# Layer-0 attention: per-row bias and weighting arithmetic moved from the Vector engine to GpSimd

A Trainium2 kernel in raw Bass, reviewed for correctness before it was run.

## The reference

~~~python
import numpy as np
import jax
import jax.numpy as jnp
def _softmax(x, axis=-1):
    return jax.nn.softmax(x, axis=axis)
def _gelu(x):
    return jax.nn.gelu(x, approximate=True)
def _silu(x):
    return jax.nn.silu(x)
def _sigmoid(x):
    return jax.nn.sigmoid(x)
def _layernorm(x, axis=-1, eps=1e-05):
    m = jnp.mean(x, axis=axis, keepdims=True)
    v = jnp.var(x, axis=axis, keepdims=True)
    return (x - m) / jnp.sqrt(v + eps)
def _scatter_add(tgt, idx, src, axis=0):
    return tgt.at[idx].add(src)
def _segment_sum(src, seg, n):
    return jax.ops.segment_sum(src, seg, n)
kernel_name = 'mk_gnn_preln_d4_gnn_r32_810ac8'
def setup_inputs(seed: int=0):
    np.random.seed(seed)
    _w = jnp.asarray
    def _rec_inputs():
        import jax
        import jax.numpy as jnp
        _gk = jax.random.key(seed)
        x = -0.0005121 + 1.001 * jax.random.normal(jax.random.fold_in(_gk, 1), (3125, 64), jnp.float32)
        _s = jax.random.randint(jax.random.fold_in(_gk, 2), (50000,), 0, 3125, jnp.int32)
        _d = jax.random.randint(jax.random.fold_in(_gk, 3), (50000,), 0, 3125, jnp.int32)
        _loop = jnp.arange(3125, dtype=jnp.int32)
        src = jnp.concatenate([_s, _d, _loop])
        dst = jnp.concatenate([_d, _s, _loop])
        _o = jnp.argsort(dst, stable=True)
        src = src[_o]
        dst = dst[_o]
        edge_attr_64 = 0.000241658 + 0.999772 * jax.random.normal(jax.random.fold_in(_gk, 12), (103125, 64), jnp.float32)
        edge_attr_8 = 0.000113954 + 0.49997 * jax.random.normal(jax.random.fold_in(_gk, 13), (103125, 8), jnp.float32)
        edge_weight = jax.random.uniform(jax.random.fold_in(_gk, 15), (103125,), jnp.float32, 0.0, 1.39999)
        return (x, src, dst, edge_attr_64, edge_attr_8, edge_weight)
    x, src, dst, edge_attr_64, edge_attr_8, edge_weight = _rec_inputs()
    def _L0_gnn_setup():
        import jax, jax.numpy as jnp
        import numpy as np
        NEG_SLOPE = 0.2
        LN_EPS = 1e-05
        key = jax.random.key(seed)
        k1, k2, k3, k4 = jax.random.split(key, 4)
        N, E, Din, Dout = (50000, 31250, 64, 64)
        h = jax.random.normal(k1, (N, Din), dtype=jnp.float32)
        edge_index = jax.random.randint(k2, (2, E), 0, N, dtype=jnp.int32)
        W = jax.random.normal(k3, (Dout, Din), dtype=jnp.float32) / np.sqrt(Din)
        a = jax.random.normal(k4, (1, 2 * Dout), dtype=jnp.float32) * 0.1
        ln_gamma = jnp.ones((Dout,), dtype=jnp.float32)
        ln_beta = jnp.zeros((Dout,), dtype=jnp.float32)
        return {'h': h, 'edge_index': edge_index, 'W': W, 'a': a, 'ln_gamma': ln_gamma, 'ln_beta': ln_beta}
    _L0_gnn_all = _L0_gnn_setup()
    _L0_gnn_in = {k: v for k, v in _L0_gnn_all.items() if k in ('W', 'a', 'ln_gamma', 'ln_beta')}
    del _L0_gnn_all
    def _L1_gnn_setup():
        import jax, jax.numpy as jnp
        import numpy as np
        N, K, D, S, B, H = (256, 16, 64, 8, 64, 4)
        E = N * K
        F = D * (1 + S)
        HID = 64
        def _mlp(x, W1, W2, W3):
            h = jax.nn.gelu(x @ W1)
            h = jax.nn.gelu(h @ W2)
            return h @ W3
        key = jax.random.key(seed)
        ks = jax.random.split(key, 12)
        def w(k, shape):
            return jax.random.normal(k, shape, jnp.float32) / np.sqrt(shape[0])
        node_feat = jax.random.normal(ks[0], (N, D), jnp.float32)
        edge_sh = jax.random.normal(ks[1], (E, S), jnp.float32) * 0.5
        edge_inv = jax.random.normal(ks[2], (E, B), jnp.float32)
        edge_weight_cutoff = jax.random.uniform(ks[3], (E,), jnp.float32, 0.05, 1.4)
        edge_src = jax.random.randint(ks[4], (E,), 0, N, jnp.int32)
        edge_dst = jnp.repeat(jnp.arange(N, dtype=jnp.int32), K)
        return {'node_feat': node_feat, 'edge_sh': edge_sh, 'edge_inv': edge_inv, 'edge_weight_cutoff': edge_weight_cutoff, 'Wk1': w(ks[5], (B, HID)), 'Wk2': w(ks[6], (HID, HID)), 'Wk3': w(ks[7], (HID, F)), 'Wv1': w(ks[8], (B, HID)), 'Wv2': w(ks[9], (HID, HID)), 'Wv3': w(ks[10], (HID, F)), 'W_logit': jax.random.normal(ks[11], (2 * D, H), jnp.float32) / np.sqrt(2 * D), 'W_out': jax.random.normal(jax.random.fold_in(key, 99), (F, D), jnp.float32) / np.sqrt(F), 'edge_src': edge_src, 'edge_dst': edge_dst}
    _L1_gnn_all = _L1_gnn_setup()
    _L1_gnn_in = {k: v for k, v in _L1_gnn_all.items() if k in ('Wk1', 'Wk2', 'Wk3', 'Wv1', 'Wv2', 'Wv3', 'W_logit', 'W_out')}
    del _L1_gnn_all
    def _L2_gnn_setup():
        import jax, jax.numpy as jnp
        import numpy as np
        N_NODES = 50000
        N_EDGES = 25000
        F_IN = 64
        CHANNELS = 64
        ATTN_SLOPE = 0.2
        OUT_SLOPE = 0.3
        key = jax.random.key(seed)
        ks = jax.random.split(key, 7)
        x = jax.random.normal(ks[0], (N_NODES, F_IN), dtype=jnp.float32)
        edge_src = jax.random.randint(ks[1], (N_EDGES,), 0, N_NODES, dtype=jnp.int64)
        edge_dst = jax.random.randint(ks[2], (N_EDGES,), 0, N_NODES, dtype=jnp.int64)
        W = jax.random.normal(ks[3], (F_IN, CHANNELS), dtype=jnp.float32) / np.sqrt(F_IN)
        a_src = jax.random.normal(ks[4], (CHANNELS,), dtype=jnp.float32) / np.sqrt(CHANNELS)
        a_dst = jax.random.normal(ks[5], (CHANNELS,), dtype=jnp.float32) / np.sqrt(CHANNELS)
        b = jnp.zeros((CHANNELS,), dtype=jnp.float32)
        return {'x': x, 'W': W, 'a_src': a_src, 'a_dst': a_dst, 'b': b, 'edge_src': edge_src, 'edge_dst': edge_dst}
    _L2_gnn_all = _L2_gnn_setup()
    _L2_gnn_in = {k: v for k, v in _L2_gnn_all.items() if k in ('W', 'a_src', 'a_dst', 'b')}
    del _L2_gnn_all
    def _L3_gnn_setup():
        import jax, jax.numpy as jnp
        import numpy as np
        N_NODES = 3125
        N_EDGES = 100000
        DIM = 64
        key = jax.random.key(seed)
        k1, k2, k3, k4 = jax.random.split(key, 4)
        features = jax.random.normal(k1, (N_NODES, DIM), dtype=jnp.float32)
        attn_w = jax.random.normal(k2, (2 * DIM,), dtype=jnp.float32) / np.sqrt(2 * DIM)
        src = jax.random.randint(k3, (N_EDGES,), 0, N_NODES, dtype=jnp.int32)
        dst = jax.random.randint(k4, (N_EDGES,), 0, N_NODES, dtype=jnp.int32)
        return {'features': features, 'attn_w': attn_w, 'src': src, 'dst': dst}
    _L3_gnn_all = _L3_gnn_setup()
    _L3_gnn_in = {k: v for k, v in _L3_gnn_all.items() if k in ('attn_w',)}
    del _L3_gnn_all
    return {'x': x, 'src': src, 'dst': dst, 'edge_attr_64': edge_attr_64, 'edge_attr_8': edge_attr_8, 'edge_weight': edge_weight, 'L0_gnn_W': _L0_gnn_in['W'], 'L0_gnn_a': _L0_gnn_in['a'], 'L0_gnn_ln_gamma': _L0_gnn_in['ln_gamma'], 'L0_gnn_ln_beta': _L0_gnn_in['ln_beta'], 'L1_gnn_Wk1': _L1_gnn_in['Wk1'], 'L1_gnn_Wk2': _L1_gnn_in['Wk2'], 'L1_gnn_Wk3': _L1_gnn_in['Wk3'], 'L1_gnn_Wv1': _L1_gnn_in['Wv1'], 'L1_gnn_Wv2': _L1_gnn_in['Wv2'], 'L1_gnn_Wv3': _L1_gnn_in['Wv3'], 'L1_gnn_W_logit': _L1_gnn_in['W_logit'], 'L1_gnn_W_out': _L1_gnn_in['W_out'], 'L2_gnn_W': _L2_gnn_in['W'], 'L2_gnn_a_src': _L2_gnn_in['a_src'], 'L2_gnn_a_dst': _L2_gnn_in['a_dst'], 'L2_gnn_b': _L2_gnn_in['b'], 'L3_gnn_attn_w': _L3_gnn_in['attn_w']}
def reference(x, src, dst, edge_attr_64, edge_attr_8, edge_weight, L0_gnn_W, L0_gnn_a, L0_gnn_ln_gamma, L0_gnn_ln_beta, L1_gnn_Wk1, L1_gnn_Wk2, L1_gnn_Wk3, L1_gnn_Wv1, L1_gnn_Wv2, L1_gnn_Wv3, L1_gnn_W_logit, L1_gnn_W_out, L2_gnn_W, L2_gnn_a_src, L2_gnn_a_dst, L2_gnn_b, L3_gnn_attn_w):
    import jax
    import jax.numpy as jnp
    def _L0_gnn_ref(h, edge_index, W, a, ln_gamma, ln_beta):
        import jax, jax.numpy as jnp
        import numpy as np
        NEG_SLOPE = 0.2
        LN_EPS = 1e-05
        N, Dout = (h.shape[0], W.shape[0])
        src, dst = (edge_index[0], edge_index[1])
        hW = h @ W.T
        a1, a2 = (a[0, :Dout], a[0, Dout:])
        s1 = hW @ a1
        s2 = hW @ a2
        e = jax.nn.leaky_relu(s1[src] + s2[dst], NEG_SLOPE)
        m = jax.ops.segment_max(e, src, num_segments=N)
        ex = jnp.exp(e - m[src])
        denom = jax.ops.segment_sum(ex, src, num_segments=N)
        att = ex / denom[src]
        msg = att[:, None] * hW[src]
        h_prime = jnp.zeros_like(hW).at[dst].add(msg)
        x = hW + h_prime
        mu = jnp.mean(x, axis=-1, keepdims=True)
        var = jnp.var(x, axis=-1, keepdims=True)
        return (x - mu) * jax.lax.rsqrt(var + LN_EPS) * ln_gamma + ln_beta
    def _L1_gnn_ref(node_feat, edge_sh, edge_inv, edge_weight_cutoff, Wk1, Wk2, Wk3, Wv1, Wv2, Wv3, W_logit, W_out, edge_src, edge_dst):
        import jax, jax.numpy as jnp
        import numpy as np
        N, K, D, S, B, H = (256, 16, 64, 8, 64, 4)
        E = N * K
        F = D * (1 + S)
        HID = 64
        def _mlp(x, W1, W2, W3):
            h = jax.nn.gelu(x @ W1)
            h = jax.nn.gelu(h @ W2)
            return h @ W3
        n_nodes = node_feat.shape[0]
        n_edges, d = (edge_src.shape[0], node_feat.shape[1])
        s = edge_sh.shape[1]
        x_src = node_feat[edge_src]
        def f(W1, W2, W3):
            tp = (x_src[:, :, None] * edge_sh[:, None, :]).reshape(n_edges, d * s)
            out1 = jnp.concatenate([x_src, tp], axis=-1)
            out2 = _mlp(edge_inv, W1, W2, W3)
            return out1 * out2
        edge_key = f(Wk1, Wk2, Wk3)
        q = node_feat[edge_dst]
        k0 = edge_key[:, :d]
        k1 = edge_key[:, d:].reshape(n_edges, d, s)
        scal = jnp.concatenate([q * k0, jnp.einsum('ed,eds,es->ed', q, k1, edge_sh)], axis=-1)
        edge_logit = scal @ W_logit
        node_logit_max = jax.ops.segment_max(edge_logit, edge_dst, num_segments=n_nodes)
        exp = edge_weight_cutoff[:, None] * jnp.exp(edge_logit - node_logit_max[edge_dst])
        z = jax.ops.segment_sum(exp, edge_dst, num_segments=n_nodes)
        z = jnp.where(z == 0.0, 1.0, z)
        alpha = exp / z[edge_dst]
        edge_v = f(Wv1, Wv2, Wv3)
        edge_v = edge_v.reshape(n_edges, H, F // H) * jnp.sqrt(jax.nn.relu(alpha))[:, :, None]
        edge_v = edge_v.reshape(n_edges, F)
        node_out = jax.ops.segment_sum(edge_v, edge_dst, num_segments=n_nodes)
        return node_out @ W_out
    def _L2_gnn_ref(x, W, a_src, a_dst, b, edge_src, edge_dst):
        import jax, jax.numpy as jnp
        import numpy as np
        N_NODES = 50000
        N_EDGES = 25000
        F_IN = 64
        CHANNELS = 64
        ATTN_SLOPE = 0.2
        OUT_SLOPE = 0.3
        N = x.shape[0]
        h = x @ W
        s_src = h @ a_src
        s_dst = h @ a_dst
        e = jax.nn.leaky_relu(s_src[edge_src] + s_dst[edge_dst], ATTN_SLOPE)
        m = jax.ops.segment_max(e, edge_dst, num_segments=N)
        ex = jnp.exp(e - m[edge_dst])
        denom = jax.ops.segment_sum(ex, edge_dst, num_segments=N)
        alpha = ex / jnp.maximum(denom[edge_dst], 1e-09)
        out = jax.ops.segment_sum(alpha[:, None] * h[edge_src], edge_dst, num_segments=N) + b
        return jax.nn.leaky_relu(out, OUT_SLOPE)
    def _L3_gnn_ref(features, attn_w, src, dst):
        import jax, jax.numpy as jnp
        import numpy as np
        N_NODES = 3125
        N_EDGES = 100000
        DIM = 64
        n = features.shape[0]
        d = features.shape[1]
        a_src, a_dst = (attn_w[:d], attn_w[d:])
        s_src = features @ a_src
        s_dst = features @ a_dst
        e = jax.nn.leaky_relu(s_src[src] + s_dst[dst], negative_slope=0.01)
        emax = jax.ops.segment_max(e, dst, num_segments=n)
        ee = jnp.exp(e - emax[dst])
        denom = jax.ops.segment_sum(ee, dst, num_segments=n)
        alpha = ee / denom[dst]
        h = jax.ops.segment_sum(alpha[:, None] * features[src], dst, num_segments=n)
        return jax.nn.elu(h)
    edge_index = jnp.stack([src, dst])
    h = jnp.maximum(_layernorm(x, axis=-1), 0.0)
    x = x + _L0_gnn_ref(h, edge_index, L0_gnn_W, L0_gnn_a, L0_gnn_ln_gamma, L0_gnn_ln_beta)
    h = jnp.maximum(_layernorm(x, axis=-1), 0.0)
    x = x + _L1_gnn_ref(h, edge_attr_8, edge_attr_64, edge_weight, L1_gnn_Wk1, L1_gnn_Wk2, L1_gnn_Wk3, L1_gnn_Wv1, L1_gnn_Wv2, L1_gnn_Wv3, L1_gnn_W_logit, L1_gnn_W_out, src, dst)
    h = jnp.maximum(_layernorm(x, axis=-1), 0.0)
    x = x + _L2_gnn_ref(h, L2_gnn_W, L2_gnn_a_src, L2_gnn_a_dst, L2_gnn_b, src, dst)
    h = jnp.maximum(_layernorm(x, axis=-1), 0.0)
    x = x + _L3_gnn_ref(h, L3_gnn_attn_w, src, dst)
    return x
_drawn_inputs = setup_inputs
def setup_inputs(seed=0):
    import zlib
    import numpy as np
    out = dict(_drawn_inputs(seed))
    spreads = {'L0_gnn_ln_gamma': (1.0, 0.2), 'L0_gnn_ln_beta': (0.0, 0.1), 'L2_gnn_b': (0.0, 0.1)}
    factors = {'L1_gnn_Wk1': 3.424,
     'L1_gnn_Wk2': 3.451,
     'L1_gnn_Wk3': 3.244,
     'L1_gnn_W_logit': 3.356,
     'L2_gnn_a_dst': 8.0,
     'L3_gnn_attn_w': 8.0}
    for name, (base, spread) in spreads.items():
        noise = np.random.default_rng([zlib.crc32(name.encode()), seed]).standard_normal(out[name].shape)
        drawn = base * np.exp(spread * noise) if base else spread * noise
        out[name] = jnp.asarray(drawn.astype(out[name].dtype))
    for name, factor in factors.items():
        out[name] = (out[name] * factor).astype(out[name].dtype)
    return out
~~~

## The kernel before

This version passed the check below.

Parts that the change does not touch are left out, as marked.

~~~python
from contextlib import ExitStack, contextmanager
import concourse.bass as bass
from concourse import mybir
P = 128
N, D, E = 3125, 64, 103125
NB = -(-N // P)
NP = NB * P
W = 808
K = 4
T = W // K
TW = K * P
S = 8
CT = P // S
CN = -(-T // CT)
PAD_SRC, PAD_DST = NP, NP - 1
GE = 512
GN = P * W // GE
G1 = GN - P
KE = GE // P
WD = 20
WN = -(-N // WD)
BW = NB * WD
SL = 360
HALVES = ((0, 14), (14, NB))
PV = NB - 1 + -(-N // 512)
WIDE = 12
PANELS = WN // WIDE
INSIDE = 8
QUARTERS = ((0, 7), (7, 6), (13, 6), (19, 6))
assert GN + WN - 1 <= SL and SL % 8 == 0
COLS = 512
NJ = -(-N // COLS)
CROW = 3126
CSIZE = NP * N
FAR = 1.0e9
BIG = 1.0e30
EPS = 1e-5
HEADS = ((0, 10), (10, 28), (28, 46), (46, 64))
ORDER = (0, 2, 1, 3)
HROWS = NP + P
C_ID, C_SEL, C_NID = 0, P, P + 4 * P
C_AFTER, C_WRAP = C_NID + NB, C_NID + NB + P
C_FOLD = C_WRAP + P
C_ALL = C_FOLD + 16 * K
C_GROUP = C_ALL + COLS
C_END = C_GROUP + 6
class Steps:
    def __init__(self, eng, sem):
        self.eng, self.sem, self.n, self.var = eng, sem, 0, None
    def ran(self, ins):
        ins.then_inc(self.sem, 1)
        self.n += 1
    def settle(self):
        if self.var is None:
            if self.n:
# ... lines 56 to 69 left out
def build(nc, x_in, src_in, dst_in, dst_before, dst_after, ea64, ea8, ew, w0, a0, gam, bet, wk1, wk2, wk3, wv1, wv2, wv3,
          wlog, wout, w2, a2s, a2d, b2, aw3, const, out):
    F32, BF16, F16, I32 = mybir.dt.float32, mybir.dt.bfloat16, mybir.dt.float16, mybir.dt.int32
    ALU, ACT, AX = mybir.AluOpType, mybir.ActivationFunctionType, mybir.AxisListType.X
    c_flat = nc.dram_tensor("c_flat", (CSIZE, 1), F32).ap()
    c_rows = c_flat.rearrange("(b p f) o -> b p (f o)", b=NB, p=P)
    c_cols = c_flat.rearrange("(b p f) o -> p b (f o)", b=NB, p=P)
    slots = nc.dram_tensor("slots", (SL * P, BW), F32).ap()
    slots_v = slots.rearrange("(q p s) f -> q p s f", p=P, s=4)
    mask_rows = nc.dram_tensor("mask_rows", (NB, P, N), BF16).ap()
    h_table = nc.dram_tensor("h_table", (HROWS, D), F32).ap()
    placed = nc.dram_tensor("placed", (P * W + NP, D), F32).ap()
    placed_v = placed[0:P * W, :].rearrange("(p c) f -> p (c f)", p=P)
    xs_dump = nc.dram_tensor("xs_dump", (P, W * D), F32).ap()
    sh_rows = nc.dram_tensor("sh_rows", (2, CN, 3 * S, CT * TW), BF16).ap()
    hs_dump = nc.dram_tensor("hs_dump", (T, D, TW), F32).ap()
    run_rows = nc.dram_tensor("run_rows", (P * W, D), F32).ap()
    carry_rows = nc.dram_tensor("carry_rows", (HROWS, D), F32).ap()
    run_v = run_rows.rearrange("(p c) f -> p (c f)", p=P)
    with ExitStack() as ctx:
        def sb(name, shape, dt=F32):
            return ctx.enter_context(nc.sbuf_tensor(name, shape, dt))
        def sem(name):
            return ctx.enter_context(nc.semaphore(name))
# ... lines 94 to 124 left out
        ARENA = 34624
# ... lines 126 to 171 left out
        NF = 7
# ... lines 173 to 194 left out
        slope_score = sb("slope_score", [P, NB])
        lw = [sb(f"lw{i}", [P, D]) for i in range(2)]
        mxt = sb("mxt", [P, NB])
        tmp_n = sb("tmp_n", [P, NB, D])
# ... lines 199 to 255 left out
        banks = ctx.enter_context(nc.psum_tensor("banks", [P, 8 * COLS], F32))
        ps = [banks[:, i * COLS:(i + 1) * COLS] for i in range(8)]
        phase = sem("phase")
        pe_go, pool_go, dve_go = sem("pe_go"), sem("pool_go"), sem("dve_go")
        dve_steps = sem("dve_steps")
        loaded, wloaded, consts = sem("loaded"), sem("wloaded"), sem("consts")
# ... lines 262 to 282 left out
        mask_out = [sem(f"mask_out{i}") for i in range(2)]
        row_maxed, bias_ready, scored = sem("row_maxed"), sem("bias_ready"), sem("scored")
        sp_go = sem("sp_go")
        masked, maxed = sem("masked"), sem("maxed")
        arg_ready, exp_ready, p_ready, pv_done = (
            sem("arg_ready"), sem("exp_ready"), sem("p_ready"), sem("pv_done"))
        mt_ps, mt_sb, stat_sb, mrow_ps, mrow_sb = (
            sem("mt_ps"), sem("mt_sb"), sem("stat_sb"), sem("mrow_ps"), sem("mrow_sb"))
        ot_sb, agg_ps = sem("ot_sb"), sem("agg_ps")
        act_q, act_a, act_r = sem("act_q"), sem("act_a"), sem("act_r")
        table_out = sem("table_out")
        ea_in = [sem(f"ea_in{i}") for i in range(2)]
        gathered = [sem(f"gathered{i}") for i in range(2)]
        xs_out = [sem(f"xs_out{i}") for i in range(2)]
        hs_out = [sem(f"hs_out{i}") for i in range(2)]
        u_ready, ut_ps, ut_sb = sem("u_ready"), sem("ut_ps"), sem("ut_sb")
        sht_in = [sem(f"sht_in{i}") for i in range(2)]
        h1_ps, h1_sb, h2_ps, h2k_sb, h2v_sb = (
            sem("h1_ps"), sem("h1_sb"), sem("h2_ps"), sem("h2k_sb"), sem("h2v_sb"))
        tb_ps, bt_sb, half_k, yk_ps, prod_sb, lg_ps, lg_sb = (
            sem("tb_ps"), sem("bt_sb"), sem("half_k"), sem("yk_ps"), sem("prod_sb"), sem("lg_ps"), sem("lg_sb"))
        fold_ps, fold_sb = sem("fold_ps"), sem("fold_sb")
        chain_d, chain_p = sem("chain_d"), sem("chain_p")
        split_in, ot_clear, weights_in = sem("split_in"), sem("ot_clear"), sem("weights_in")
        split_sb, split_out = sem("split_sb"), [sem(f"split_out{i}") for i in range(2)]
        raw_in = [sem(f"raw_in{i}") for i in range(2)]
        tile_in = [sem(f"tile_in{i}") for i in range(2)]
        hidden_in = [sem(f"hidden_in{i}") for i in range(2)]
        xa_sb, xa_ps, xat_sb = sem("xa_sb"), sem("xa_ps"), sem("xat_sb")
        tv_ps, y_ps, dt_sb, vt_sb, msg_ps, msg_sb, msgx_ps, run_sb = (
            sem("tv_ps"), sem("y_ps"), sem("dt_sb"), sem("vt_sb"), sem("msg_ps"), sem("msg_sb"),
            sem("msgx_ps"), sem("run_sb"))
        half_ps = sem("half_ps")
        msgr_sb, pool_steps = sem("msgr_sb"), sem("pool_steps")
        run_out = [sem(f"run_out{i}") for i in range(2)]
        carry_zeroed, carries_in = sem("carry_zeroed"), sem("carries_in")
        carry_out, sums_in = sem("carry_out"), [sem(f"sums_in{i}") for i in range(2)]
        x_ready, x_out = sem("x_ready"), sem("x_out")
        def barrier(eng, k):
            eng.drain().then_inc(phase, 1)
            eng.wait_ge(phase, 5 * k)
        def at(sem_, value, eng):
            if not (isinstance(value, int) and value <= 0):
                eng.wait_ge(sem_, value)
        def fence(eng, go):
            eng.sem_inc(go, 1)
        def panel(g):
            lo = g * WIDE
            n = WIDE if g < PANELS - 1 else WN - lo
            return lo, n, (GN - 1 + lo + n - 1) // 4
        def copied_after(g, i):
            return 4 * (59 + 4 * g) + 1 + 2 * i
        def stored_after(g, i):
            return 4 * (60 + 4 * g + i)
        block = ctx.enter_context(nc.Block())
        def each(first, last, body):
            for b in range(first, last):
                body(b, b % 4, b // 4, b // 2)
        @block.sync
        def _(sp):
            sp.dma_start(walkc, const[:, C_ALL:C_END]).then_inc(walk_in, 16)
            for tile, rows in ((dgi, dst_in), (sgi, src_in)):
                rows = rows.rearrange("p w -> (p w)").rearrange("(g n) -> g n", n=GE)
                sp.dma_start(tile[:, 0, :], rows[0:P, :]).then_inc(walk_in, 16)
# ... lines 347 to 373 left out
            def flush(q, par):
                sp.wait_ge(summed, q * 4 + 4)
                if not isinstance(q, int):
                    fence(sp, sp_go)
                sp.dma_start(slots_v[q], fbuf[par]).then_inc(flushed[par], 16)
            def store_panel(g, i):
                lo, n, _ = panel(g)
                cols = min(n * WD, N - lo * WD)
                b, nb = QUARTERS[i]
                sp.wait_ge(relaid_sb, 4 * g + i + 1)
                sp.dma_start(c_cols[:, b:b + nb, lo * WD:lo * WD + cols],
                             relaid[i][:, 0:nb * n * WD].rearrange("p (b f) -> p b f", b=nb)[:, :, 0:cols]).then_inc(relaid_out[i], 16)
            for i in range(SL // 8):
# ... lines 387 to 389 left out
                if lo < W * D:
                    n = min(CROW, W * D - lo)
                    sp.dma_start(placed_v[:, lo:lo + n], zeros[:, 0:n]).then_inc(placed_zeroed, 16)
            for g in range(PANELS):
# ... lines 394 to 398 left out
            def load4(b, r):
                sp.dma_start(ctile4[r % 4], c_rows[b]).then_inc(c4_in[r % 4], 16)
            sp.wait_ge(placed_zeroed, 16 * -(-W * D // CROW))
            sp.wait_ge(table_out, 16)
# ... lines 403 to 406 left out
            def load_pass(rows, tiles, arrived, used, base):
                n = len(tiles)
                def one(b, r, quarter=None, half=None):
                    if not (isinstance(b, int) and b < n):
                        sp.wait_ge(used, b + (base + 1 - n))
                        if not isinstance(b, int):
                            fence(sp, sp_go)
                    sp.dma_start(tiles[r % n], rows[bass.ds(b, 1), :, :].rearrange("o p f -> (o p) f")).then_inc(arrived[r % n], 16)
                for b in range(n):
                    one(b, b)
                each(n, NB, one)
            def store_mask(b, r):
                sp.wait_ge(masked, b + 1)
                if not isinstance(b, int):
                    fence(sp, sp_go)
                sp.dma_start(mask_rows[bass.ds(b, 1), :, :].rearrange("o p f -> (o p) f"), mask[r % 2]).then_inc(mask_out[r % 2], 16)
            def turn4(b, r, quarter, half):
                store_mask(b, r)
                sp.wait_ge(p_ready, b - 1)
                if not isinstance(b, int):
                    fence(sp, sp_go)
                load4(b + 2, r + 2)
            for b in range(2):
# ... lines 430 to 443 left out
            def components_stored(c):
                sp.wait_ge(split_out[c % 2], 16 * 6 * (c // 2 + 1))
            sp.wait_ge(p_ready, NB)
            sp.wait_ge(agg_ps, 4)
            load_components(0)
# ... lines 449 to 550 left out
            for k, layer in enumerate((2, 3)):
                if k:
                    sp.wait_ge(pv_done, PV * 2)
                load_pass(mask_rows, mask4, mask_in, maxed, NB * k)
                load_pass(c_rows, ctile, c_in, p_ready, NB * (1 + k))
            barrier(sp, 6)
            sp.wait_ge(x_ready, 1)
# ... lines 558 to 560 left out
        @block.gpsimd
        def _(pool):
            def landed(q):
                pool.wait_ge(flushed[0], 16 * (q // 2 + 1))
                pool.wait_ge(flushed[1], 16 * ((q + 1) // 2))
            def gather_panel(g):
                lo, n, _ = panel(g)
                if g >= 2:
                    pool.wait_ge(relaid_sb, 4 * g - 4)
                for w in range(lo, lo + n):
                    q = min(max((GN - 1 + lo + n - 1) // 4, 53 + 4 * g + (w - lo) // 3), SL // 4 - 1)
                    if (w - lo) % 3 == 0:
                        landed(q)
                    pool.indirect_dma_start(out=win[g % 2][:, (w - lo) * BW:(w - lo + 1) * BW], out_offset=None, in_=slots[0:(q + 1) * 4 * P, :],
                                            in_offset=bass.IndirectOffsetOnAxis(ap=slot_i[:, w:w + 1], axis=0)).then_inc(win_in[g % 2], 16)
            def find_rows(lo, hi):
                for b in range(lo, hi):
                    if b >= NF:
                        pool.wait_ge(row_counted, b - NF + 1)
                    pool.indirect_dma_start(out=found[b % NF], out_offset=None, in_=dst_in,
                                            in_offset=bass.IndirectOffsetOnAxis(ap=row_i[:, b:b + 1], axis=0)).then_inc(row_found[b % NF], 16)
            pool.wait_ge(rows_ready, 1)
            find_rows(0, NB)
            pool.wait_ge(row_counted, NB)
            for g in range(PANELS):
                gather_panel(g)
            pool.wait_ge(placed_zeroed, 16 * -(-W * D // CROW))
            pool.wait_ge(carry_zeroed, 16)
            pool.wait_ge(table_out, 16)
            barrier(pool, 1)
            pool.wait_ge(p_ready, NB)
            pool.wait_ge(agg_ps, 4)
            for v in (wb, wl, k3[4], wo[4], wo[5], sht[0], sht[1]):
                z = pool.memset(v, 0.0)
            z.then_inc(setup_p, 1)
            for b in range(NB):
                if b in (0, HALVES[1][0]):
                    pool.wait_ge(h_ready, 3 if b == 0 else 4)
                pool.indirect_dma_start(out=placed, out_offset=bass.IndirectOffsetOnAxis(ap=start_i[:, b:b + 1], axis=0),
                                        in_=h[:, b, :], in_offset=None).then_inc(placed_out, 16)
            pool.wait_ge(table_out, 32)
            pool.indirect_dma_start(out=seed[:, :], out_offset=None, in_=h_table,
                                    in_offset=bass.IndirectOffsetOnAxis(ap=dsti[:, 0:1], axis=0)).then_inc(seed_in, 16)
            def p1_gather(t, par, n):
                if n is not None:
                    pool.wait_ge(xs_out[par], n * 16)
                    pool.wait_ge(u_ready, t - 1)
                if not isinstance(t, int):
                    fence(pool, pool_go)
                for k in range(K):
                    if k == 1:
                        at(bt_sb, t * 2 - 5, pool)
                    elif k == 2:
                        at(prod_sb, t - 3, pool)
                    elif k == 3:
                        at(bt_sb, t * 2 - 4, pool)
                    pool.indirect_dma_start(out=xs[par][:, k * D:(k + 1) * D], out_offset=None, in_=h_table,
                                            in_offset=bass.IndirectOffsetOnAxis(ap=srci[:, t * K + k:t * K + k + 1], axis=0)).then_inc(gathered[par], 16)
            pool.wait_ge(loaded, 16 * 6)
            p1_gather(0, 0, None)
            p1_gather(1, 1, None)
            for t in range(2, T):
                p1_gather(t, t % 2, t // 2)
            barrier(pool, 2)
            for v in sht2:
                z = pool.memset(v, 0.0)
            z.then_inc(setup_p, 1)
            summing = Steps(pool, pool_steps)
            summing.do(pool.memset(run[1], 0.0))
            barrier(pool, 3)
            def p2_run(t, par):
                pool.wait_ge(msgr_sb, t + 1)
                at(run_sb, t, pool)
                at(run_out[par], t // 2 * 16, pool)
                for c in range(K):
                    before = run[par][:, (c - 1) * D:c * D] if c else run[1 - par][:, (K - 1) * D:K * D]
                    summing.do(pool.tensor_tensor(carried, before, same_prev[:, t * K + c:t * K + c + 1].to_broadcast([P, D]), ALU.mult))
                    step = pool.tensor_tensor(run[par][:, c * D:(c + 1) * D], carried, msgr[:, c * D:(c + 1) * D], ALU.add)
                    if c < K - 1:
                        summing.do(step)
                    else:
                        step.then_inc(run_sb, 1)
            def p2_xa(t, par):
                pool.wait_ge(tile_in[par], (t // 2 + 1) * 16)
                at(xa_ps, t - 1, pool)
                ac = logit.rearrange("p h c -> p c h")[:, t * K:(t + 1) * K, :]
                o = xa[par].rearrange("p (c f) -> p c f", c=K)
                i0 = xs2[par].rearrange("p (c f) -> p c f", c=K)
                for hd, (lo, hi) in enumerate(HEADS):
                    pool.tensor_tensor(o[:, :, lo:hi], i0[:, :, lo:hi], ac[:, :, hd:hd + 1].to_broadcast([P, K, hi - lo]), ALU.mult)
                pool.tensor_tensor(x0[par].rearrange("p (c f) -> p c f", c=K), i0, ac[:, :, 0:1].to_broadcast([P, K, D]), ALU.mult).then_inc(xa_sb, 1)
            for t in range(T + 4):
                if t < T:
                    p2_xa(t, t % 2)
                if t > 3:
                    p2_run(t - 4, t % 2)
            barrier(pool, 4)
            for b in range(NB):
# ... lines 659 to 667 left out
        def _(pe):
# ... lines 669 to 686 left out
            def step(s, r):
                pe.wait_ge(hot_ready, s + 1)
                pe.wait_ge(left_ready, s + 1)
                at(summed, s - 1, pe)
                if not isinstance(s, int):
                    fence(pe, pe_go)
                for k in range(KE):
                    last = pe.matmul(ps[4 + r % 2][:, 0:BW], row_hot[r][:, k * P:(k + 1) * P], col_hot[r][:, k * BW:(k + 1) * BW],
# ... lines 695 to 718 left out
            def node_stage(k, layer):
# ... lines 720 to 731 left out
                for j in range(NJ) if k == 0 else ():
                    if j == 4:
                        pe.wait_ge(proj_sb, 4)
                    n = min(COLS, NP - j * COLS)
                    pe.matmul(ps[(4 + j) % 8][:, 0:n], vrep[:, :], ht[:, j * COLS:j * COLS + n], start=True, stop=True).then_inc(brow_ps, 1)
            def sums(base, rows):
                def body(b, par, i):
                    pe.wait_ge(p_ready, b + (base + 1))
                    if not isinstance(b, int):
                        fence(pe, pe_go)
                    for j in range(NJ):
                        n = min(COLS, N - j * COLS)
                        last = pe.matmul(ps[j][0:rows, 0:n], proj[:, b, 2:rows + 2] if base else lw[par][:, :], ptile[par][:, j * COLS:j * COLS + n],
                                         start=b == 0, stop=b == NB - 1)
                        if b == NB - 1 or j == NJ - 1:
# ... lines 747 to 832 left out
            for t in range(-1, T + 4):
# ... lines 834 to 842 left out
                if edge(t - 3):
                    p1_logits(t - 3)
                pe.wait_ge(h1_sb, min(t + 2, T))
                if group_done(t - 4):
                    p1_fold((t - 4) // 4)
# ... lines 848 to 948 left out
        def _(act):
# ... lines 950 to 1006 left out
            def l0_mask(b, r, quarter, half):
                act.wait_ge(c4_in[r], quarter * 16 + 16)
                if not (isinstance(b, int) and b < 2):
                    act.wait_ge(row_maxed, b - 1)
                    act.wait_ge(mask_out[r % 2], half * 16)
                act.activation(mask[r % 2], ctile4[r], ACT.Relu, bias=big[:, :], scale=-BIG).then_inc(masked, 1)
            def l0_score(b, r):
                act.wait_ge(bias_ready, b + 1)
                at(exp_ready, b - 1, act)
                act.activation(stile[r % 2], brow[:, 0:N], ACT.Identity, bias=mx[r][:, 0:1], scale=0.2).then_inc(scored, 1)
            def l0_exp(b, r):
                act.wait_ge(arg_ready, b + 1)
                at(pv_done, b - 1, act)
                act.activation(ptile[r % 2], stile[r % 2], ACT.Exp).then_inc(exp_ready, 1)
            def l0_turn(b, r, quarter, half):
                l0_exp(b, r)
# ... lines 1023 to 1105 left out
            def p2_back(t):
                act.wait_ge(msgx_ps, t + 1)
                at(run_sb, t, act)
                act.activation(msgr, ps[7][:, 0:TW // 2], ACT.Copy).then_inc(msgr_sb, 1)
            for t in range(-1, T + 2):
                if 0 <= t - 2:
# ... lines 1112 to 1119 left out
            for k, layer in enumerate((2, 3)):
# ... lines 1121 to 1128 left out
                def score(b, r):
                    act.activation(stile4[r], big_m[:, 0:N], ACT.Identity,
                                   bias=proj[:, b, 0:1]).then_inc(scored, 1)
                def exp(b, r):
                    act.wait_ge(arg_ready, b + (NB * (1 + k) + 1))
                    at(pv_done, b + (PV * (1 + k) - 1), act)
                    act.activation(ptile[r % 2], stile4[r], ACT.Exp).then_inc(exp_ready, 1)
                def turn(b, r, quarter, half):
                    exp(b, r)
# ... lines 1138 to 1156 left out
        def _(dve):
            st = Steps(dve, dve_steps)
            do, ran, settle = st.do, st.ran, st.settle
            V = nc.vector
# ... lines 1161 to 1205 left out
            for k in range(KE):
                dve.wait_ge(key_ps, 2 + k)
                V.tensor_tensor(offset[:, k, :], ps[k][:, 0:SL], base20, ALU.subtract).then_inc(key_sb, 1)
            dve.wait_ge(loaded, 16 * 6)
            ran(V.tensor_tensor(same_prev[:, :], dsti[:, :], dprev, ALU.is_equal))
# ... lines 1211 to 1251 left out
            copies = {copied_after(g, i): (g, i) for g in range(INSIDE) for i in range(4)}
            assert max(copies) < SL
            def row_search(s):
                if s == 14:
# ... lines 1256 to 1261 left out
                if s == 32:
                    do(V.tensor_reduce(out=cnt, in_=c3_, op=ALU.add, axis=AX))
                    do(V.tensor_scalar(row_f, cnt, -1.0, 0.0, ALU.add, ALU.max))
                    V.tensor_copy(out=row_i[:, :], in_=row_f).then_inc(rows_ready, 1)
                if 48 <= s < 48 + 4 * NB and s % 4 == 0:
# ... lines 1267 to 1269 left out
                    V.scalar_tensor_tensor(junk_b, found[b % NF], nid[:, b:b + 1], ones[:, 0:1].to_broadcast([P, W]),
                                           ALU.is_le, ALU.mult, accum_out=cnt_in[:, b:b + 1]).then_inc(row_counted, 1)
                if s == 150:
                    dve.wait_ge(row_counted, NB)
                    do(V.scalar_tensor_tensor(cnt, row_f, float(W), cnt_in, ALU.mult, ALU.add))
                    ran(V.memset(upto[:, 0:1], 0.0))
                    ran(V.tensor_copy(out=upto[:, 1:NB + 1], in_=cnt))
                    settle()
                    V.tensor_copy(out=upto[:, 1:2], in_=cnt[:, 0:1]).then_inc(counted, 1)
                if s == 160:
                    dve.wait_ge(shifted, 1)
                    do(V.tensor_tensor(exist[:, :], cnt, ps[3][:, 0:NB], ALU.subtract))
                    do(V.tensor_scalar(exist[:, :], exist[:, :], 1.0, None, ALU.min))
                    do(V.tensor_scalar(cnt, cnt, -1.0, 0.0, ALU.add, ALU.max))
                    do(V.tensor_copy(out=end_i[:, :], in_=cnt))
                    ran(V.tensor_scalar(row_f, exist[:, :], -1.0, 1.0, ALU.mult, ALU.add))
# ... lines 1286 to 1308 left out
            for i in range(4):
                copy_panel(INSIDE, i)
            ran(V.tensor_reduce(out=nfull[:, 0:1], in_=same_prev[:, :], op=ALU.min, axis=AX))
            ran(V.tensor_reduce(out=nfull[:, 1:2], in_=same_next[:, :], op=ALU.min, axis=AX))
            for i in range(4):
                copy_panel(INSIDE + 1, i)
# ... lines 1315 to 1322 left out
            ran(V.tensor_copy(out=main[:, 1, 0:2], in_=ps[4][0:D, 0:2]))
            settle()
            ran(V.tensor_scalar(vrep[:, :], ones[0:D, :], main[:, 0, 1:2], None, ALU.mult))
            signal(setup_d)
            def bc(v):
                return v.rearrange("p (b o) -> p b o", o=1).to_broadcast([P, v.shape[1], D])
            def norm(src, dest, n, part, relu=0):
                r = slice(*HALVES[part])
                do(V.tensor_reduce(out=stat[:, 0, r], in_=src[:, r, :], op=ALU.add, axis=AX))
                do(V.tensor_scalar(stat[:, 1, r], stat[:, 0, r], 1.0 / D, None, ALU.mult))
                do(V.tensor_tensor(dest[:, r, :], src[:, r, :], bc(stat[:, 1, r]), ALU.subtract))
                do(V.tensor_tensor(tmp_n[:, r, :], dest[:, r, :], dest[:, r, :], ALU.mult))
                V.tensor_reduce(out=stat[:, 2, r], in_=tmp_n[:, r, :], op=ALU.add, axis=AX).then_inc(ln_var, 1)
                dve.wait_ge(ln_std, n)
                do(V.reciprocal(out=stat[:, 0, r], in_=stat[:, 3, r]))
                do(V.tensor_tensor(dest[:, r, :], dest[:, r, :], bc(stat[:, 0, r]), ALU.mult))
                if relu:
                    V.tensor_scalar(dest[:, r, :], dest[:, r, :], 0.0, None, ALU.max).then_inc(h_ready, 1)
                    dve.wait_ge(h_ready, relu)
            def projections(k):
                for g in range(4):
                    n = min(7, NB - 7 * g)
                    dve.wait_ge(proj_ps, 4 * k + g + 1)
                    V.tensor_copy(out=proj[:, 7 * g:7 * g + n, 0:D + 2], in_=ps[g][:, 0:n * (D + 2)].rearrange("p (b f) -> p b f", b=n)).then_inc(proj_sb, 1)
                dve.wait_ge(proj_sb, 4 * (k + 1))
            for i in range(4):
                copy_panel(INSIDE + 2, i)
            for part in range(2):
                norm(x, h, 1 + part, part, 1 + part)
            for i in range(4):
                copy_panel(INSIDE + 3, i)
            projections(0)
            for i in range(4):
                copy_panel(INSIDE + 4, i)
            dve.wait_ge(brow_sb, NJ)
            do(V.tensor_scalar(firstc[:, 1:2], nid[:, 0:1], float(NP), firstc[:, 0:1], ALU.add, ALU.subtract))
            do(V.scalar_tensor_tensor(firstc[:, 1:2], firstc[:, 1:2], nfull[:, 1:2], firstc[:, 0:1], ALU.mult, ALU.add))
            do(V.tensor_copy(out=carry_i[:, :], in_=firstc[:, 1:2]))
            barrier(dve, 1)
            def l0_top(b, r, between=None):
                sc = proj[:, b, 0:1]
                dve.wait_ge(masked, b + 1)
                if not isinstance(b, int):
                    fence(dve, dve_go)
                m = mx[r]
                V.tensor_tensor_reduce(out=unused, in0=brow[:, 0:N], in1=mask[r % 2], scale=1.0, scalar=-3.0e38,
                                       op0=ALU.subtract, op1=ALU.max, accum_out=m[:, 0:1]).then_inc(row_maxed, 1)
                if between:
                    between()
                dve.wait_ge(row_maxed, b + 1)
                do(V.tensor_scalar(m[:, 1:2], m[:, 0:1], lowest[:, :], sc, ALU.max, ALU.add))
                do(V.scalar_tensor_tensor(m[:, 2:3], m[:, 1:2], 0.2, m[:, 1:2], ALU.mult, ALU.max))
                ran(V.tensor_scalar(m[:, 1:2], m[:, 2:3], -1.0, sc, ALU.mult, ALU.add))
                V.scalar_tensor_tensor(m[:, 0:1], sc, 0.2, m[:, 2:3], ALU.mult, ALU.subtract).then_inc(bias_ready, 1)
            def l0_mid(b, r):
                dve.wait_ge(scored, b + 1)
                V.scalar_tensor_tensor(stile[r % 2], brow[:, 0:N], mx[r][:, 1:2], stile[r % 2], ALU.add, ALU.max).then_inc(arg_ready, 1)
            def l0_back(b, r):
                at(pv_done, b - 1, dve)
                dve.wait_ge(exp_ready, b + 1)
                m, par = mx[r], r % 2
                ran(V.scalar_tensor_tensor(ptile[par], ptile[par], 1.0, ctile4[r], ALU.min, ALU.mult, accum_out=m[:, 3:4]))
                settle()
                do(V.tensor_scalar(m[:, 2:3], m[:, 3:4], 0.0, m[:, 3:4], ALU.is_equal, ALU.add))
                do(V.reciprocal(out=m[:, 2:3], in_=m[:, 2:3]))
                V.tensor_scalar(lw[par][:, 0:D], feat[:, b, :], m[:, 2:3], None, ALU.mult).then_inc(p_ready, 1)
            def l0_turn(b, r, quarter, half):
                l0_top(b + 2, (r + 2) % 4, lambda: l0_mid(b + 1, (r + 1) % 4))
                l0_back(b, r)
            do(V.tensor_reduce(out=lowest[:, :], in_=brow[:, 0:N], op=ALU.min, axis=AX))
            l0_top(0, 0)
            l0_top(1, 1)
            l0_mid(0, 0)
            l0_turn(0, 0, 0, 0)
            l0_turn(1, 1, 0, 0)
            each(2, NB - 2, l0_turn)
            l0_mid(NB - 1, (NB - 1) % 4)
            l0_back(NB - 2, (NB - 2) % 4)
            l0_back(NB - 1, (NB - 1) % 4)
            def collect(k, rows, part):
                for g in (0, 1) if part == 0 else (2, 3):
                    n = min(7, NB - 7 * g)
                    dve.wait_ge(agg_ps, 4 * k + g + 1)
                    ran(V.tensor_copy(out=agg[:, 7 * g:7 * g + n, 0:rows], in_=ps[g][:, 0:n * rows].rearrange("p (b f) -> p b f", b=n)))
                settle()
            def row_bc(v):
                return v.rearrange("p (o f) -> p o f", o=1)
            def clear_tail(k):
                dve.wait_ge(pv_done, PV * (k + 1))
                V.memset(ot[:, N:NP], 0.0).then_inc(ot_clear, 1)
            clear_tail(0)
            for part in range(2):
                r = slice(*HALVES[part])
                row = [P, r.stop - r.start, D]
                collect(0, D, part)
                do(V.tensor_tensor(h[:, r, :], agg[:, r, 0:D], feat[:, r, :], ALU.add))
                norm(h, h, 3 + 2 * part, part)
                do(V.tensor_tensor(h[:, r, :], h[:, r, :], row_bc(gamb[:, :]).to_broadcast(row), ALU.mult))
# ... lines 1421 to 1423 left out
            def split_step(c, i):
# ... lines 1425 to 1431 left out
                high, mid, low = (p[r] for p in parts[0 if i < 5 else 1])
                settle()
                if i % 4 == 1:
                    ran(V.tensor_copy(out=high, in_=v))
                elif i % 4 == 2:
                    ran(V.tensor_tensor(v, v, high, ALU.subtract))
                elif i % 4 == 3:
                    ran(V.tensor_copy(out=mid, in_=v))
                elif i == 4:
                    ran(V.tensor_tensor(low, v, mid, ALU.subtract))
                else:
                    V.tensor_tensor(low, v, mid, ALU.subtract).then_inc(split_sb, 1)
            for i in range(9):
                split_step(0, i)
# ... lines 1446 to 1454 left out
            ran(V.tensor_copy(out=gate_b[0:4, :], in_=ps[4][0:4, P:2 * P]))
            ran(V.tensor_tensor_scan(into_s, same_prev[:, :], same_prev[:, :], 1.0, ALU.mult, ALU.min))
            ran(V.tensor_tensor_scan(out_s[:, ::-1], same_next[:, ::-1], same_next[:, ::-1], 1.0, ALU.mult, ALU.min))
            settle()
            for gate, of in ((gate_prev, same_prev[:, :]), (gate_next, same_next[:, :]), (into_m, into_s), (out_m, out_s),
                             (gate_fm[:, :], gate_f[0:4, :]), (gate_bm[:, :], gate_b[0:4, :])):
# ... lines 1461 to 1474 left out
            def fill(t, par, c):
                if c == 0:
                    before, keep = (seed[:, :], None) if isinstance(t, int) and t == 0 else (xd[1 - par][:, (K - 1) * D:K * D], 0)
                    if keep is None:
                        return V.tensor_copy(out=xd[par][:, 0:D], in_=before)
# ... lines 1480 to 1556 left out
            for hd in range(4):
                after(n + hd + 1)
                V.tensor_tensor(logit[:, hd, :], logit[:, hd, :], fwd[:, hd, :], ALU.subtract).then_inc(act_q, 1)
            dve.wait_ge(split_in, 16)
            ran(V.memset(bwd[:, :, W - 1], 0.0))
# ... lines 1562 to 1589 left out
            def p2_values(t, j):
                dve.wait_ge(y_ps, t * 5 + j + 1)
                dve.wait_ge(dt_sb, t * 4 + min(j, 3) + 1)
                at(half_ps if j < 2 else msg_ps, t, dve)
                if j < 4:
# ... lines 1595 to 1625 left out
            for k, layer in enumerate((2, 3)):
# ... lines 1627 to 1629 left out
                def largest(b, r, quarter, half):
                    dve.wait_ge(mask_in[r], quarter * 16 + (16 + (7 if r == 0 else 6) * 16 * k))
                    at(maxed, b + NB * k, dve)
                    if b == 0:
                        V.tensor_scalar(big_m[:, 0:N], mask4[r], proj[:, b, 0:1], -1.0, ALU.subtract, ALU.mult).then_inc(maxed, 1)
                    else:
                        V.scalar_tensor_tensor(big_m[:, 0:N], mask4[r], proj[:, b, 0:1], big_m[:, 0:N], ALU.subtract, ALU.max,
# ... lines 1637 to 1639 left out
                for j in range(NJ):
                    n = min(4, NB - 4 * j)
                    dve.wait_ge(mt_ps, NJ * k + j + 1)
                    V.tensor_reduce(out=mxt[:, 4 * j:4 * j + n], in_=ps[j][:, 0:n * P].rearrange("p (b n) -> p b n", b=n),
                                    op=ALU.max, axis=AX).then_inc(mt_sb, 1)
                dve.wait_ge(mt_sb, NJ * (k + 1))
                do(V.tensor_tensor(stat[:, 0, :], mxt[:, :], other_of, ALU.add))
                do(V.scalar_tensor_tensor(stat[:, 1, :], stat[:, 0, :], slope, stat[:, 0, :], ALU.mult, ALU.max))
                V.tensor_tensor(stat[:, 2, :], other_of, stat[:, 1, :], ALU.subtract).then_inc(stat_sb, 1)
                V.scalar_tensor_tensor(stat[:, 3, :], other_of, slope, stat[:, 1, :], ALU.mult, ALU.subtract).then_inc(stat_sb, 1)
                ran(V.tensor_scalar(slope_score[:, :], score_of, slope, None, ALU.mult))
                for j in range(NJ):
# ... lines 1652 to 1655 left out
                def mid(b, r):
                    dve.wait_ge(scored, b + (NB * (1 + k) + 1))
                    V.scalar_tensor_tensor(stile4[r], brow[:, 0:N], slope_score[:, bass.ds(b, 1)], stile4[r], ALU.add, ALU.max).then_inc(arg_ready, 1)
                def rear(b, r, half):
                    par = r % 2
                    dve.wait_ge(exp_ready, b + (1 + NB * (1 + k)))
                    dve.wait_ge(c_in[par], half * 16 + (1 + (13 - par) * k) * 16)
                    at(pv_done, b + (PV * (1 + k) - 1), dve)
                    V.scalar_tensor_tensor(ptile[par], ptile[par], 1.0, ctile[par], ALU.min, ALU.mult).then_inc(p_ready, 1)
                def turn(b, r, quarter, half):
                    mid(b + 2, (r + 2) % 4)
# ... lines 1667 to 1673 left out
                for part in range(2):
# ... lines 1675 to 1685 left out
                    else:
                        V.tensor_scalar(h[:, r, :], agg[:, r, 0:D], 0.0, None, ALU.min).then_inc(act_q, 1)
            for part in range(2):
                r = slice(*HALVES[part])
# ... lines 1690 to 1696 left out
_INPUTS = ("x", "src", "dst", "dst_before", "dst_after", "edge_attr_64", "edge_attr_8", "edge_weight",
# ... lines 1698 to 1701 left out
def kernel(**inputs):
# ... lines 1703 to 1744 left out
    for name in _INPUTS:
        a = np.ascontiguousarray(arrays[name])
        feed[f"in_{name}"] = a
        args.append(nc.dram_tensor(f"in_{name}", a.shape, mybir.dt.from_np(a.dtype), kind="ExternalInput").ap())
    out = nc.dram_tensor("out", (N, D), mybir.dt.float32, kind="ExternalOutput").ap()
# ... lines 1750 to 1752 left out
~~~

## The change

The first graph layer spends many short `[P, 1]` Vector instructions per block, most of them followed by a wait, between the long row-wide passes. The change moves the leaky-ReLU bias chain and the scaling of `feat` into `lw` onto the idle GpSimd engine. The Vector engine keeps only the row-wide work, the zero guard and the reciprocal. A new semaphore, `weighed`, hands the reciprocal over, and `row_maxed` now starts the GpSimd chain.

~~~diff
--- before.py
+++ after.py
@@ -312,9 +312,9 @@
         tv_ps, y_ps, dt_sb, vt_sb, msg_ps, msg_sb, msgx_ps, run_sb = (
             sem("tv_ps"), sem("y_ps"), sem("dt_sb"), sem("vt_sb"), sem("msg_ps"), sem("msg_sb"),
             sem("msgx_ps"), sem("run_sb"))
         half_ps = sem("half_ps")
-        msgr_sb, pool_steps = sem("msgr_sb"), sem("pool_steps")
+        msgr_sb, pool_steps, weighed = sem("msgr_sb"), sem("pool_steps"), sem("weighed")
         run_out = [sem(f"run_out{i}") for i in range(2)]
         carry_zeroed, carries_in = sem("carry_zeroed"), sem("carries_in")
         carry_out, sums_in = sem("carry_out"), [sem(f"sums_in{i}") for i in range(2)]
         x_ready, x_out = sem("x_ready"), sem("x_out")
@@ -587,8 +587,27 @@
             pool.wait_ge(placed_zeroed, 16 * -(-W * D // CROW))
             pool.wait_ge(carry_zeroed, 16)
             pool.wait_ge(table_out, 16)
             barrier(pool, 1)
+            summing = Steps(pool, pool_steps)
+            def l0_bias(b):
+                sc, m = proj[:, b, 0:1], mx[b % 4]
+                pool.wait_ge(row_maxed, b + 1)
+                summing.do(pool.tensor_scalar(m[:, 1:2], m[:, 0:1], lowest[:, :], sc, ALU.max, ALU.add))
+                summing.do(pool.tensor_scalar(m[:, 2:3], m[:, 1:2], 0.2, m[:, 1:2], ALU.mult, ALU.max))
+                summing.do(pool.tensor_scalar(m[:, 1:2], m[:, 2:3], -1.0, sc, ALU.mult, ALU.add))
+                summing.do(pool.tensor_scalar(m[:, 0:1], sc, 0.2, None, ALU.mult))
+                pool.tensor_tensor(m[:, 0:1], m[:, 0:1], m[:, 2:3], ALU.subtract).then_inc(bias_ready, 1)
+            def l0_weight(b):
+                m = mx[b % 4]
+                pool.wait_ge(weighed, b + 1)
+                pool.tensor_scalar(lw[b % 2][:, 0:D], feat[:, b, :], m[:, 2:3], None, ALU.mult).then_inc(p_ready, 1)
+            l0_bias(0)
+            l0_bias(1)
+            for b in range(NB):
+                if b + 2 < NB:
+                    l0_bias(b + 2)
+                l0_weight(b)
             pool.wait_ge(p_ready, NB)
             pool.wait_ge(agg_ps, 4)
             for v in (wb, wl, k3[4], wo[4], wo[5], sht[0], sht[1]):
                 z = pool.memset(v, 0.0)
@@ -624,9 +643,8 @@
             barrier(pool, 2)
             for v in sht2:
                 z = pool.memset(v, 0.0)
             z.then_inc(setup_p, 1)
-            summing = Steps(pool, pool_steps)
             summing.do(pool.memset(run[1], 0.0))
             barrier(pool, 3)
             def p2_run(t, par):
                 pool.wait_ge(msgr_sb, t + 1)
@@ -1359,34 +1377,24 @@
             do(V.scalar_tensor_tensor(firstc[:, 1:2], firstc[:, 1:2], nfull[:, 1:2], firstc[:, 0:1], ALU.mult, ALU.add))
             do(V.tensor_copy(out=carry_i[:, :], in_=firstc[:, 1:2]))
             barrier(dve, 1)
             def l0_top(b, r, between=None):
-                sc = proj[:, b, 0:1]
                 dve.wait_ge(masked, b + 1)
-                if not isinstance(b, int):
-                    fence(dve, dve_go)
                 m = mx[r]
                 V.tensor_tensor_reduce(out=unused, in0=brow[:, 0:N], in1=mask[r % 2], scale=1.0, scalar=-3.0e38,
                                        op0=ALU.subtract, op1=ALU.max, accum_out=m[:, 0:1]).then_inc(row_maxed, 1)
                 if between:
                     between()
-                dve.wait_ge(row_maxed, b + 1)
-                do(V.tensor_scalar(m[:, 1:2], m[:, 0:1], lowest[:, :], sc, ALU.max, ALU.add))
-                do(V.scalar_tensor_tensor(m[:, 2:3], m[:, 1:2], 0.2, m[:, 1:2], ALU.mult, ALU.max))
-                ran(V.tensor_scalar(m[:, 1:2], m[:, 2:3], -1.0, sc, ALU.mult, ALU.add))
-                V.scalar_tensor_tensor(m[:, 0:1], sc, 0.2, m[:, 2:3], ALU.mult, ALU.subtract).then_inc(bias_ready, 1)
             def l0_mid(b, r):
                 dve.wait_ge(scored, b + 1)
                 V.scalar_tensor_tensor(stile[r % 2], brow[:, 0:N], mx[r][:, 1:2], stile[r % 2], ALU.add, ALU.max).then_inc(arg_ready, 1)
             def l0_back(b, r):
                 at(pv_done, b - 1, dve)
                 dve.wait_ge(exp_ready, b + 1)
                 m, par = mx[r], r % 2
-                ran(V.scalar_tensor_tensor(ptile[par], ptile[par], 1.0, ctile4[r], ALU.min, ALU.mult, accum_out=m[:, 3:4]))
-                settle()
+                do(V.scalar_tensor_tensor(ptile[par], ptile[par], 1.0, ctile4[r], ALU.min, ALU.mult, accum_out=m[:, 3:4]))
                 do(V.tensor_scalar(m[:, 2:3], m[:, 3:4], 0.0, m[:, 3:4], ALU.is_equal, ALU.add))
-                do(V.reciprocal(out=m[:, 2:3], in_=m[:, 2:3]))
-                V.tensor_scalar(lw[par][:, 0:D], feat[:, b, :], m[:, 2:3], None, ALU.mult).then_inc(p_ready, 1)
+                V.reciprocal(out=m[:, 2:3], in_=m[:, 2:3]).then_inc(weighed, 1)
             def l0_turn(b, r, quarter, half):
                 l0_top(b + 2, (r + 2) % 4, lambda: l0_mid(b + 1, (r + 1) % 4))
                 l0_back(b, r)
             do(V.tensor_reduce(out=lowest[:, :], in_=brow[:, 0:N], op=ALU.min, axis=AX))
~~~

## The check

The check is the build for the chip, then a run in the instruction-level simulator with its race detector on. The run must end, and the outputs must be finite and agree with the reference within bounds. The ways it can end:

A. it passes
B. a data race: two accesses to the same memory (SBUF, PSUM or DRAM) that nothing orders, a PSUM bank conflict among them
C. a semaphore race: a wait that different increments can meet, or an increment or clear that is not ordered with a wait and can change what the wait sees
D. deadlock or hang: instructions wait on each other for ever, whether the build finds the cycle, the simulator stops, or the run times out
E. NaN or inf turns up in an output or on the way
F. wrong values: finite, but they differ from the reference by more than the check allows
G. a read of memory that was never written or still holds another tile's data, or an access out of bounds
H. the build refuses the kernel: no space, an operand or instruction that the hardware rules do not allow, or a check of the builder such as low-precision accumulation
I. the chip stops the program with an error

## The review, before the run

**Arithmetic.** The GpSimd chain computes the same values. `m1 = max(m0, lowest) + sc`, `m2 = max(0.2*m1, m1)` and `m1 = -m2 + sc` are unchanged. The old fused `0.2*sc - m2` is split into a multiply and a subtract in fp32. All operands are in SBUF, so the rule that GpSimd cannot touch PSUM holds.

**Counts.** NB is 25. `row_maxed`, `bias_ready`, `weighed` and `p_ready` each rise by one per block. GpSimd runs `l0_bias` for 0, 1, then b+2, and `l0_weight` for 0 to 24. `p_ready` ends at 25, as `pool.wait_ge(p_ready, NB)` expects. Later layers raise it from the Vector engine only after barriers. `Steps(pool, pool_steps)` is created earlier but only once, so its count runs on correctly.

**Deadlock.**
- `l0_weight(b)` follows `l0_bias(b+2)`, which needs the reduction of block b+2. `l0_turn(b)` issues that reduction before `l0_back(b)`.
- That reduction needs `masked` at b+3, hence `load4(b+2)`, hence `p_ready >= b-1`, which comes from `l0_weight(b-2)`, already reachable.
- The tail (`l0_mid(24)`, `l0_back(23)`, `l0_back(24)`) matches the last two weights. No cycle was found.

**`mx` slots, four deep.**
- Column 0: the reduction of b+4 follows the wait on `scored` for b, which covers ACT's read and GpSimd's last write.
- Column 1: `l0_mid(b)` is ordered behind GpSimd through `bias_ready` and `scored`. Reuse is ordered through `row_maxed`.
- Column 2: the Vector engine overwrites it after `exp_ready`, which follows `bias_ready`. GpSimd reads it after `weighed`, and its reuse by b+4 follows several `summing.do` waits.

**`lw` and `ptile`.** The Vector engine waits `at(pv_done, b - 1, dve)` before the work that raises `weighed`, so PE has finished block b-2 before GpSimd rewrites `lw[b % 2]`. The masked `ptile` is settled by `do` before `weighed`, so `p_ready` still covers it.

**`lowest`, `proj`, `feat`.** `lowest` is written with `do` before the first `row_maxed`. `proj` is finished before barrier 1. The definition of `feat` is not shown; it is presumably visible to the GpSimd block.

**`unused`, the least trusted place.** Every `l0_top` writes the full-width throwaway result `out=unused`. Before, `dve.wait_ge(row_maxed, b + 1)` followed each reduction, with several `do` calls behind it. That served the `[P, 1]` read and also put the Vector engine's own write to `unused` behind a completed semaphore. Both are gone.

At the start, `l0_top(0, 0)` and `l0_top(1, 1)` now run with only `masked >= 2` between them. ACT raises that without waiting for any reduction, because `l0_mask` skips its `row_maxed` wait for b < 2. Nothing orders the two writes to `unused`.

The next pair is also open. `l0_mid(0)` waits `scored >= 1`, and `masked >= 3` carries only `row_maxed >= 1`; both prove reduction 0, not reduction 1. So reduction 2 can meet reduction 1. From then on, the `do` in each `l0_back` closes the gap.

The hazard is write-after-write on one engine, and nobody reads the data, so values would not suffer. The question is whether the detector exempts same-engine writes. The surrounding code suggests it does not. `l0_score` has ACT wait on its own `exp_ready` only to rewrite `stile`, and `settle()` stands before `upto[:, 1:2]` is written again. The Trainium skill's VectorE page also says the pipeline drain is no data-visibility fence between consecutive Vector instructions.

**Build.** GpSimd `tensor_scalar` with one immediate and one pointer, or two fp32 pointers, should be accepted. One more semaphore should fit.

Chances: A 0.38, B 0.50, C 0.02, D 0.02, E 0.01, F 0.01, G 0.01, H 0.04, I 0.01.

Forecast: B.

## The result

The version failed with a data race.

~~~text
RaceCondition: Single-core race (core 0)
WRITE(arena) without proper synchronization with prior op WRITE(arena) which is DVE instruction #1987, but this WRITE is only synchronized with DVE instructions through #1986.
Prior Instruction I-48488 : DVE TENSOR_TENSOR_REDUCE_SUB_MAX wait:S[masked]>=1 out=[dt.bfloat16@arena_set+56402:[[69248, 128], [1, 3125]], dt.float32@mx0_set:[[4, 128], [1, 1]]] in=[dt.float32@arena_set:[[34624, 128], [1, 3125]], dt.bfloat16@arena_set+43900:[[69248, 128], [1, 3125]], -300000000000000000000000000000000000000, 1] isa_opcode=174 verify=True op_name=TENSOR_TENSOR_REDUCE_SUB_MAX rd1_en=True subdim=0 shape=CustomDveShape.TTSS imm2=0.0 row=1 perf_max=0 stateful=False 
Current Instruction I-48490 : DVE TENSOR_TENSOR_REDUCE_SUB_MAX wait:S[masked]>=2 out=[dt.bfloat16@arena_set+56402:[[69248, 128], [1, 3125]], dt.float32@mx1_set:[[4, 128], [1, 1]]] in=[dt.float32@arena_set:[[34624, 128], [1, 3125]], dt.bfloat16@arena_set+47026:[[69248, 128], [1, 3125]], -300000000000000000000000000000000000000, 1] isa_opcode=174 verify=True op_name=TENSOR_TENSOR_REDUCE_SUB_MAX rd1_en=True subdim=0 shape=CustomDveShape.TTSS imm2=0.0 row=1 perf_max=0 stateful=False 
~~~

## The repair

A later version passed the same check. Against the failing version:

~~~diff
--- before.py
+++ after.py
@@ -416,19 +416,19 @@
                     one(b, b)
                 each(n, NB, one)
             def store_mask(b, r):
                 sp.wait_ge(masked, b + 1)
                 if not isinstance(b, int):
                     fence(sp, sp_go)
                 sp.dma_start(mask_rows[bass.ds(b, 1), :, :].rearrange("o p f -> (o p) f"), mask[r % 2]).then_inc(mask_out[r % 2], 16)
             def turn4(b, r, quarter, half):
                 store_mask(b, r)
-                sp.wait_ge(p_ready, b - 1)
+                sp.wait_ge(weighed, b - 1)
                 if not isinstance(b, int):
                     fence(sp, sp_go)
                 load4(b + 2, r + 2)
             for b in range(2):
                 store_mask(b, b)
             each(2, NB - 2, turn4)
             for b in range(NB - 2, NB):
                 store_mask(b, b % 4)
             for par in range(2):
@@ -1378,18 +1378,19 @@
             do(V.tensor_copy(out=carry_i[:, :], in_=firstc[:, 1:2]))
             barrier(dve, 1)
             def l0_top(b, r, between=None):
                 dve.wait_ge(masked, b + 1)
                 m = mx[r]
                 V.tensor_tensor_reduce(out=unused, in0=brow[:, 0:N], in1=mask[r % 2], scale=1.0, scalar=-3.0e38,
                                        op0=ALU.subtract, op1=ALU.max, accum_out=m[:, 0:1]).then_inc(row_maxed, 1)
                 if between:
                     between()
+                dve.wait_ge(row_maxed, b + 1)
             def l0_mid(b, r):
                 dve.wait_ge(scored, b + 1)
                 V.scalar_tensor_tensor(stile[r % 2], brow[:, 0:N], mx[r][:, 1:2], stile[r % 2], ALU.add, ALU.max).then_inc(arg_ready, 1)
             def l0_back(b, r):
                 at(pv_done, b - 1, dve)
                 dve.wait_ge(exp_ready, b + 1)
                 m, par = mx[r], r % 2
                 do(V.scalar_tensor_tensor(ptile[par], ptile[par], 1.0, ctile4[r], ALU.min, ALU.mult, accum_out=m[:, 3:4]))
                 do(V.tensor_scalar(m[:, 2:3], m[:, 3:4], 0.0, m[:, 3:4], ALU.is_equal, ALU.add))
~~~

## Which parts matter

Each of these was run through the same check:

- only the part of the repair at lines 425 to 425 (from `sp.wait_ge(p_ready, b - 1)`) of the failing version: failed with a data race, as before
- only the part of the repair at lines 1387 to 1387 (from `def l0_mid(b, r):`) of the failing version: passed the check

## Why

**The fault.** `l0_top` sends the full-width result of its reduction to one shared throwaway buffer on every call: `V.tensor_tensor_reduce(out=unused, ...)`. Only the accumulator column moves from block to block, through the four tiles of `m = mx[r]`.

Before the change, each reduction was followed by `dve.wait_ge(row_maxed, b + 1)`. That wait guarded the `[P, 1]` read in the bias chain. It also made the Vector engine wait for its own reduction, including the write to `unused`, before issuing the next one. The change moved the bias chain to GpSimd and put the wait there, as `pool.wait_ge(row_maxed, b + 1)`. On the Vector engine, the wait and the `do` calls behind it went away together.

**How the message arises.** The code issues these in order on the Vector engine:

1. `do(V.tensor_reduce(out=lowest[:, :], ...))`
2. `l0_top(0, 0)`: waits for `masked` >= 1, then writes `unused` and `mx[0]`
3. `l0_top(1, 1)`: waits for `masked` >= 2, then writes `unused` and `mx[1]`

The report matches steps 2 and 3. The prior instruction has `wait:S[masked]>=1` and writes `mx0_set`. The current one has `wait:S[masked]>=2` and writes `mx1_set`. Both write 3125 bf16 elements per partition at `arena_set+56402`. Their mask inputs differ (43900 and 47026), as `mask[r % 2]` should.

The only wait between the two reductions is on `masked`. ACT raises it in `l0_mask`, which skips `act.wait_ge(row_maxed, b - 1)` for `b < 2`. So the second `masked` increment says nothing about the first reduction. The Vector engine is ordered after its own work only "through #1986", while the first reduction is #1987. #1986 is probably the `lowest` reduction, settled by `do`, but the body of `do` is not among the printed lines.

**The repair.** The added last line of `l0_top`, `dve.wait_ge(row_maxed, b + 1)`, restores the missing wait. `l0_top(0, 0)` now ends only when `row_maxed` reaches 1, so the write to `unused` has finished before `l0_top(1, 1)` starts. The same holds for every later pair. Placed after `between()`, it lets `l0_mid` of the previous block be issued before the Vector engine stops to wait.

The part runs decide the matter. This line alone passed the check. The other part alone, which replaces `sp.wait_ge(p_ready, b - 1)` with `sp.wait_ge(weighed, b - 1)`, failed with a data race as before. That part changes when SP may reload a `ctile4` slot, and has nothing to do with this fault.

**Cure or silence.** The line puts a real completion wait between the two writes, so it cures the ordering. As far as the printed lines show, it does not change any value the kernel uses: the two writes carry separate accumulators, and no printed line reads `unused`.

**Not settled.** The run stopped at the first pair. Whether reduction 2 would also have raced with reduction 1 was not run, and it depends on ACT's turn order, whose lines are partly left out. Giving `unused` two alternating buffers was not run either.

## On a chip

Probably only the checker objects: both unordered writes land in a throwaway buffer that no printed line reads, while the maxima go to separate `mx` tiles and are awaited by GpSimd. This rests on the code shown. The Trainium skill's VectorE page measures stale same-engine reads after writes without a semaphore, but does not measure two such writes in a row, so the final bytes of `unused` on a chip are not established.

## The review in hindsight

The review forecast B and named the exact pair. The deciding step was reading the removed `dve.wait_ge(row_maxed, b + 1)` as doing a second job: besides the `[P, 1]` read, it ordered the engine's own write to `unused`. It then checked whether the remaining wait could stand in, and found that `l0_mask` skips its `row_maxed` wait for `b < 2`.

Whether the detector exempts writes by one engine was left open, but argued from the code: the `settle()` before `upto[:, 1:2]` is written again. The report confirms that reading.

One claim went beyond the evidence. "So reduction 2 can meet reduction 1" was stated flatly, though it rests on what `masked >= 3` carries, and part of ACT's turn order is left out. No run shows that pair.

## What to carry to other kernels

When a dependent computation moves to another engine and its wait moves with it, list everything the old wait ordered on the engine it left, including that engine's own earlier writes. Look especially at throwaway outputs that every trip writes to one address: the race detector here counts two unordered writes by the Vector engine, even if no printed line reads the data. Check the first trips separately, since a wait skipped for small trip numbers can leave them without ordering that later trips may get indirectly.
